# A change to a kernel

A Trainium2 kernel in raw Bass. Each change is traced through the code before it is run; then its result is given, and at the end why.

## The inputs

From the reference program:

~~~python
kernel_name = 'mk_flamingo_gated_d2_seqx_r8_b441f3'
~~~

The reference program's inputs, by name, type and shape:

~~~text
x: float32 [64, 128, 128]
ctx_1024: float32 [64, 77, 128]
mask_Bx1xSxS2_if1: int32 [64, 1, 128, 77]
mask_BxS2_ff1: float32 [64, 77]
g_xattn: float32 [2]
g_ffn: float32 [2]
L0_xattn_Wv: float32 [128, 128]
L0_xattn_Wk: float32 [128, 128]
L0_xattn_Wq: float32 [128, 128]
L0_xattn_Wo: float32 [128, 128]
L0_xattn_bo: float32 [128]
L0_ffn_router_w: float32 [128, 8]
L0_ffn_up_w: float32 [8, 128, 512]
L0_ffn_down_w: float32 [8, 512, 128]
L1_xattn_Wq: float32 [128, 128]
L1_xattn_bq: float32 [128]
L1_xattn_Wk: float32 [128, 128]
L1_xattn_bk: float32 [128]
L1_xattn_Wv: float32 [128, 128]
L1_xattn_bv: float32 [128]
L1_xattn_Wo: float32 [128, 128]
L1_xattn_bo: float32 [128]
L1_ffn_rw1: float32 [128, 512]
L1_ffn_rb1: float32 [512]
L1_ffn_rw2: float32 [512, 8]
L1_ffn_rb2: float32 [8]
L1_ffn_W1: float32 [8, 128, 512]
L1_ffn_b1: float32 [8, 512]
L1_ffn_W2: float32 [8, 512, 128]
L1_ffn_b2: float32 [8, 128]
~~~

## The kernel

This version passes the check below. Parts that the changes do not touch are left out, as marked.

~~~python
from contextlib import ExitStack
import numpy as np
import concourse.bass as bass
from concourse import mybir
F32 = mybir.dt.float32
F16 = mybir.dt.float16
BF16 = mybir.dt.bfloat16
I32 = mybir.dt.int32
ALU = mybir.AluOpType
ACT = mybir.ActivationFunctionType
AX = mybir.AxisListType.X
B, S, D = 64, 128, 128
K2 = 77
H, HD = 16, 8
G = 4
E, HID = 8, 512
C = HID // 128
TB = 4
# ... lines 19 to 24 stand in the diff
EPS = 1e-5
BQ, BK, BV, BO1, BO0, B2, RB2 = 0, 512, 1024, 1152, 1280, 1408, 1408 + E * D
NBIAS = RB2 + E
C_ID, C_NQ, C_NK, C_SEL, C_UP, C_LOW, C_HALF, C_EPS = 0, 128, 129, 130, 133, 197, 261, 265
NCONST = C_EPS + TB
def wait(eng, sem, value):
    if isinstance(value, int) and value <= 0:
        return
    eng.wait_ge(sem, value)
def loaded(i, p):
    return 8 * (i - p) + 16
def flamingo(nc, x, ctx_in, mask0, mask1, gates_in, consts, wq, wk, wv, wo, biases, rw0, up, down, rw1, rw2, b1, rb1, out):
    with ExitStack() as ctx:
        def sb(name, shape, dt):
            return ctx.enter_context(nc.sbuf_tensor(name, shape, dt))
        def sem(name):
            return ctx.enter_context(nc.semaphore(name))
        made = {}
        def shared_sem(name):
            if name not in made:
                made[name] = sem(name)
            return made[name]
        x_all = sb("x_all", [128, B, D], F32)
        cst = sb("cst", [128, NCONST], F32)
        ident_bf = sb("ident_bf", [128, 128], BF16)
        ones_all = sb("ones_all", [128, 128], BF16)
        ones_bf = ones_all[0:3, :]
        tg = sb("tg", [128, 4], F32)
# ... lines 53 to 56 left out
        bias_bf = sb("bias_bf", [3, NBIAS], BF16)
# ... lines 58 to 64 left out
        rw0_hl = sb("rw0_hl", [128, 2, E], F16)
        rw1_hl = sb("rw1_hl", [128, 2, HID], F16)
        rw2_hl = sb("rw2_hl", [128, 2, C, E], F16)
# ... lines 68 to 73 left out
        xn = sb("xn", [128, 2, D], F32)
# ... lines 75 to 79 left out
        v_s = sb("v_s", [K2, 2, H, 32], F32)
        mx = sb("mx", [128, H], F32)
        sd = sb("sd", [128, 4, G, K2], F32)
        NP, NPT = H * K2, H * 128
        shared = sb("shared", [128, max(NP + NPT, 2 * C * TOK)], F32)
        p_s = shared[:, 0:NP].rearrange("q (j g k) -> q j g k", j=4, g=G)
        pt_s = shared[0:K2, NP:NP + NPT].rearrange("k (j g q) -> k j g q", j=4, g=G)
# ... lines 87 to 93 stand in the diff
        h32 = sb("h32", [128, C, TOK], F32)
        h_hl = shared[:, 0:2 * C * TOK].bitcast(F16).rearrange("p (a t c n) -> p a t c n", a=2, t=2, c=C)
        lg = sb("lg", [128, TB, E], F32)
        cmp_a = sb("cmp_a", [128, TB, E, E], F32)
        cmp_b = sb("cmp_b", [128, TB, E, E], F32)
        rank = sb("rank", [128, TB, E], F32)
        lmax = sb("lmax", [128, TB], F32)
        lsum = sb("lsum", [128, TB], F32)
        gate = sb("gate", [128, B, E], F32)
        ps_s = ctx.enter_context(nc.psum_tensor("ps_s", [128, 4, 512], F32))
        ps_a = ctx.enter_context(nc.psum_tensor("ps_a", [128, 512], F32))
        ps_b = ctx.enter_context(nc.psum_tensor("ps_b", [128, 512], F32))
        ps_6 = ctx.enter_context(nc.psum_tensor("ps_6", [128, 512], F32))
        ps_7 = ctx.enter_context(nc.psum_tensor("ps_7", [128, 512], F32))
        ident = cst[:, C_ID:C_ID + 128]
# ... lines 109 to 112 left out
        progs = {k: [] for k in ("sp", "act", "dve", "pool", "pe")}
        def setup_sp(sp):
            sp.dma_start(cst[:, :], consts).then_inc(m["setup_ld"], 16)
            sp.dma_start(tg[:, :], gates_in.partition_broadcast(128)).then_inc(m["setup_ld"], 16)
# ... lines 117 to 130 left out
        rb1_f = small_w[:, o:o + C]
# ... lines 132 to 149 left out
        def setup_dve(dve):
# ... lines 151 to 157 left out
            nc.vector.tensor_scalar(wq_s[:, :, :, :], wq_s[:, :, :, :], float(INV), None, ALU.mult).then_inc(m["const_ok"], 1)
# ... lines 159 to 180 left out
            sp.wait_ge(m["const_ok"], NCONST_OK)
            for k in range(3):
                sp.dma_start(pen1[k:k + 1, :, :], pen_parts[:, k, :]).then_inc(m["pen_moved"], 16)
        def attention(layer):
            o = layer * B
            n = ("x_ld0", "x_ld1", "ctx_ld0", "ctx_ld1", "mask_ld0", "mask_ld1", "pen", "st1", "st2", "st3", "st4", "xn", "xct", "xct_ev", "q", "q_hi", "q_st",
                 "kv", "v_ev", "k_hi", "k_st", "s", "mx", "sd", "p", "pt0", "pt1", "pt2", "pt3", "pe0", "pe1", "pe2", "pe3",
# ... lines 188 to 195 stand in the diff
                    sp.dma_start(x_all[:, bass.ds(i - o, 1), :], x[bass.ds(i - o, 1), :, :].rearrange("b s d -> s b d")).then_inc(s[f"x_ld{p}"], 16)
                wait(sp, s["xct"], xct_of(i - 2))
                sp.dma_start(ctx_s[:, p, :], ctx_in[bass.ds(i - o, 1), :, :].rearrange("b s d -> s (b d)")).then_inc(s[f"ctx_ld{p}"], 16)
                if layer == 0:
                    wait(sp, s["pen"], i - 1)
                    sp.dma_start(mask_s[:, p, :], mask0[bass.ds(i - o, 1), 0, :, :].rearrange("b s k -> s (b k)")).then_inc(s[f"mask_ld{p}"], 16)
            def sp_prog(sp):
# ... lines 203 to 209 stand in the diff
                    pen_sp(sp)
                with sp.Fori(o + 2, o + B - 1, 2) as i:
                    load(sp, i, 0)
                    load(sp, i + 1, 1)
            def pool_batch(pool, i, p):
                if layer == 0:
                    wait(pool, s[f"mask_ld{p}"], loaded(i, p))
                    wait(pool, s["s"], i - 1)
                wait(pool, s["st2"], i + 1)
                nc.gpsimd.tensor_tensor(rstd[:, p, :], mv[:, p, 1:2], cst[:, C_EPS:C_EPS + 1], ALU.add).then_inc(s["st3"], 1)
                if layer == 0:
# ... lines 221 to 234 stand in the diff
                pe.wait_ge(s[f"ctx_ld{p}"], loaded(i, p))
                nc.tensor.transpose(ps_7[:, 128:256], xn[:, p, :], ident)
                return nc.tensor.transpose(ps_7[:, 256:256 + K2], ctx_s[:, p, :], ident[0:K2, 0:K2])
            def prob_transposes(j, sem_):
                ps = (ps_a, ps_b)[j % 2]
# ... lines 240 to 249 stand in the diff
                        o_ = ps_6[:, g * 128:(g + 1) * 128]
                        mm = nc.tensor.matmul(o_, wq_s[:, layer, g, :], xc_t[:, p, 128:256], start=True, stop=layer == 0)
                        if layer:
                            mm = nc.tensor.matmul(o_, bias_bf[:, BQ + g * 128:BQ + (g + 1) * 128], ones_bf[:, :], start=False, stop=True)
                    mm.then_inc(s["q"], 1)
                if tail:
                    pe.wait_ge(s["pe2"], t + 1)
                    pe.wait_ge(s["pe3"], t + 1)
                    for g in range(G):
                        for j in range(4):
# ... lines 260 to 266 stand in the diff
                        nc.tensor.matmul(o_, wk_s[:, layer, g, :], xc_t[:, p, 256:256 + K2], start=True, stop=layer == 0)
                        if layer:
                            nc.tensor.matmul(o_, bias_bf[:, BK + g * 128:BK + (g + 1) * 128], ones_bf[:, 0:K2], start=False, stop=True)
                    o_ = ps_6[0:K2, G * K2:G * K2 + 128]
                    mm = nc.tensor.matmul(o_, xc_t[:, p, 256:256 + K2], wv_s[:, layer, :], start=True, stop=layer == 0)
                    if layer:
                        mm = nc.tensor.matmul(o_, ones_bf[:, 0:K2], bias_bf[:, BV:BV + 128], start=False, stop=True)
                    mm.then_inc(s["kv"], 1)
                if tail:
                    pe.wait_ge(s["u_ev"], t + 1)
                    wait(pe, s["x_new"], t)
                    for g in range(G):
                        mm = nc.tensor.transpose(ps_7[:, g * 128:(g + 1) * 128], u_s[:, g, :], ident)
                    mm.then_inc(s["ut"], 1)
                if mid:
                    pe.wait_ge(s["p"], k + 1)
# ... lines 283 to 302 stand in the diff
                            nc.tensor.matmul(o_, ident_bf[:, :], pen0[:, p:p + 1, :].broadcast_to([128, G, K2]), start=True, stop=True)
                        else:
                            nc.tensor.matmul(o_, ones_all[:, :], pen1[:, bass.ds(i - o, 1), :].broadcast_to([128, G, K2]), start=True, stop=True)
                    for g in range(G):
                        for j in range(4):
                            r = 32 * j
                            mm = nc.tensor.matmul(ps_s[:, j, g * K2:(g + 1) * K2], q_st[r:r + 32, g, :], k_st[r:r + 32, g, :],
                                                  start=False, stop=True, skip_group_check=True)
                    mm.then_inc(s["s"], 1)
                if tail:
                    pe.wait_ge(s["xct_ev"], xct_of(i + 1))
                    nc.tensor.matmul(ps_7[:, 0:128], xc_t[:, q, 0:128], wo_s[:, layer, :], start=True, stop=False)
                    bo = BO1 if layer else BO0
                    nc.tensor.matmul(ps_7[:, 0:128], ones_bf[:, :], bias_bf[:, bo:bo + 128], start=False, stop=True).then_inc(s["o"], 1)
                if mid:
# ... lines 318 to 333 stand in the diff
                    pe.wait_ge(m["const_ok"], NCONST_OK)
# ... lines 335 to 368 stand in the diff
                    nc.scalar.activation(pt_s[:, j, :, :].rearrange("k g q -> k (g q)"), ps[0:K2, :], ACT.Copy).then_inc(s[f"pe{j}"], 1)
# ... lines 370 to 388 stand in the diff
                if layer == 0:
                    wait(dve, s[f"x_ld{p}"], loaded(i, p))
                wait(dve, s["xn"], i - 1)
                nc.vector.bn_stats(stats[:, p, :], xb).then_inc(s["st1"], 1)
            def norm_aggregate(p):
                nc.vector.bn_aggr(mv[:, p, :], stats[:, p, :]).then_inc(s["st2"], 1)
            def normalise(dve, i, p, n):
                wait(dve, s["st1"], n)
                wait(dve, s["st4"], i + 1)
# ... lines 398 to 420 stand in the diff
                    nc.vector.reciprocal(rden[:, :], ut[:, :, HD]).then_inc(s["rden"], 1)
# ... lines 422 to 453 stand in the diff
            progs["pe"].append(pe_prog)
            progs["act"].append(act_prog)
# ... lines 456 to 592 stand in the diff
        def experts(layer):
            o = layer * NBLK
            n = ("w_ld", "w_hi", "w_lo", "up", "h_ev", "h_hi", "h_lo", "y", "x_new")
            s = {k: shared_sem("f_" + k) for k in n}
            ups = [shared_sem(f"f_up{c}") for c in range(C)]
# ... lines 598 to 607 stand in the diff
            def split_weights(act, dve):
                for k, dst in enumerate((up_hl[:, :, :, :], down_hl[:, :, :, :, :].rearrange("p t e c d -> p t e (c d)"))):
                    if act is not None:
                        act.wait_ge(s["w_ld"], 16 * (2 * layer + k + 1))
                        nc.scalar.activation(dst[:, 0], stage[:, :, :], ACT.Copy).then_inc(s["w_hi"], 1)
                    else:
                        dve.wait_ge(s["w_hi"], 2 * layer + k + 1)
                        nc.vector.tensor_tensor(dst[:, 1], stage[:, :, :], dst[:, 0], ALU.subtract).then_inc(s["w_lo"], 1)
            def pe_prog(pe):
                pe.wait_ge(m["phase_end"], base)
                pe.wait_ge(s["w_lo"], 2 * layer + 2)
                def up_products(i, e, u):
                    for c in range(C):
                        wait(pe, evs[c], u)
                        for k, (a, w) in enumerate(((0, 0), (1, 0), (0, 1))):
                            mm = nc.tensor.matmul(ps_s[:, c, :], up_hl[:, w, e, c * 128:(c + 1) * 128],
                                                  xt_hl[:, a, bass.ds((i - o) * TOK, TOK)], start=k == 0, stop=k == 2)
                        mm.then_inc(ups[c], 1)
                def down_products(e, u):
                    ps = (ps_a, ps_b)[e % 2]
                    pe.wait_ge(los[C - 1], u + 1)
                    wait(pe, s["x_new"], u - 1)
# ... lines 630 to 658 left out
            def act_prog(act):
                act.wait_ge(m["phase_end"], base)
                split_weights(act, None)
                with act.Fori(o, o + NBLK) as i:
                    for e in range(E):
                        u = i * E + e
                        for c in range(C):
                            act.wait_ge(ups[c], u + 1)
                            act.wait_ge(los[c], u)
                            if layer:
                                nc.scalar.activation(h32[:, c, :], ps_s[:, c, :], ACT.Relu, bias=b1_f[:, e, c:c + 1]).then_inc(evs[c], 1)
                            else:
                                nc.scalar.activation(h32[:, c, :], ps_s[:, c, :], ACT.Gelu_apprx_tanh).then_inc(evs[c], 1)
                phase_end(act)
            def pool_prog(pool):
                pool.wait_ge(m["phase_end"], base)
                phase_end(pool)
            def dve_prog(dve):
                dve.wait_ge(m["phase_end"], base)
                split_weights(None, dve)
                def hidden(e, u):
                    for c in range(C):
                        dve.wait_ge(evs[c], u + 1)
                        if c == 0:
                            wait(dve, s["y"], u - 1)
                        nc.vector.tensor_copy(h_hl[:, e % 2, 0, c, :], h32[:, c, :]).then_inc(his[c], 1)
                        dve.wait_ge(his[c], u + 1)
                        nc.vector.tensor_tensor(h_hl[:, e % 2, 1, c, :], h32[:, c, :], h_hl[:, e % 2, 0, c, :], ALU.subtract).then_inc(los[c], 1)
                def residual(i, e, u):
                    ps = (ps_a, ps_b)[e % 2]
                    dve.wait_ge(s["y"], u + 1)
                    wait(dve, s["x_new"], u)
                    for b in range(TB):
                        xb = x_all[:, bass.ds((i - o) * TB + b, 1), :].rearrange("s b d -> s (b d)")
                        gb = gate[:, bass.ds((i - o) * TB + b, 1), e:e + 1].rearrange("s b e -> s (b e)")
                        ins = nc.vector.scalar_tensor_tensor(xb, ps[:, b * 128:(b + 1) * 128], gb, xb, ALU.mult, ALU.add)
                    ins.then_inc(s["x_new"], 1)
                hidden(0, o * E)
                for e in range(E):
                    hidden((e + 1) % 2, o * E + e + 1)
                    residual(o, e, o * E + e)
                with dve.Fori(o + 1, o + NBLK - 1) as i:
                    for e in range(E):
                        hidden((e + 1) % 2, i * E + e + 1)
                        residual(i, e, i * E + e)
                i = o + NBLK - 1
                for e in range(E):
                    if e < E - 1:
                        hidden((e + 1) % 2, i * E + e + 1)
                    residual(i, e, i * E + e)
                phase_end(dve)
            progs["sp"].append(sp_prog)
            progs["pool"].append(pool_prog)
            progs["pe"].append(pe_prog)
            progs["act"].append(act_prog)
# ... lines 714 to 723 stand in the diff
        @block.sync
        def _(sp):
            for f in progs["sp"]:
                f(sp)
            store(sp)
        @block.gpsimd
# ... lines 730 to 756 left out
        both = [stack(a[f"L{l}_xattn_{name}"], G).T.reshape(D, G, 128) for l in range(2)]
# ... lines 758 to 760 left out
    bias = np.concatenate([
        stack(a["L1_xattn_bq"], 0), stack(a["L1_xattn_bk"], 0), a["L1_xattn_bv"], a["L1_xattn_bo"], a["L0_xattn_bo"],
        a["L1_ffn_b2"].reshape(-1), a["L1_ffn_rb2"]])
# ... lines 764 to 792 left out
~~~

## The check

Each version is built for the chip and then run in the instruction-level simulator with its race detector on. The run must end, and the outputs must be finite and agree with the reference within bounds. A version can fail by a data race, a semaphore race, a deadlock, NaN or inf, wrong values, a read of memory that it has not written, or a refusal by the build. The simulator fills memory that was never written with NaN and refuses most reads of bytes that still belong to an earlier tile.

## Change 1, to the kernel above

~~~diff
--- before.py
+++ after.py
@@ -19,6 +19,7 @@
 NBLK = B // TB
 TOK = TB * S
 TOPK = (4, 2)
+FREE = 320
 INV = 1.0 / np.sqrt(np.float32(HD))
 PEN0 = float(-1e20 * INV)
 FMIN = float(np.finfo(np.float32).min)
@@ -87,7 +88,8 @@
         u_s = sb("u_s", [128, G, 128], F32)
         rden = sb("rden", [128, H], F32)
         an = sb("an", [128, H, HD], F32)
-        xn4 = sb("xn4", [128, 2, TB, D], F32)
+        xn4 = sb("xn4", [128, TB, D], F32)
+        hr_hl = sb("hr_hl", [128, 2, C, 128], F16)
         wide = sb("wide", [128, B * S], F32)
         xt_hl = wide[:, :].bitcast(F16).rearrange("p (a n) -> p a n", a=2)
         bias_f = wide[0:3, 0:3 * NBIAS].rearrange("p (a n) -> p a n", a=3)
@@ -188,8 +190,27 @@
                  "u", "u_ev", "ut", "rden", "an", "o", "x_new")
             s = {k: shared_sem("a_" + k) for k in n}
             neg_q, neg_k = cst[:, C_NQ:C_NQ + 1], cst[:, C_NK:C_NK + 1]
+            CHAIN = 3 if layer else 1
+            rn = ("st", "st2", "st3", "st4", "xn", "xt", "hi", "lo", "hid", "h_ev", "h_hi", "h_lo", "l", "lg", "lmax", "sub", "exp",
+                  "cmp", "cmq", "cms", "rank", "sel", "prod", "sum", "rec", "gate")
+            z = {k: shared_sem("r_" + k) for k in rn}
+            OR = layer * NBLK
             def xct_of(i):
                 return i + 1 + 3 * layer
+            def on(i):
+                return not isinstance(i, int) or o <= i < o + B
+            def block_on(r):
+                return not isinstance(r, int) or OR <= r < OR + NBLK
+            def steps(eng, f):
+                for r in (0, 1):
+                    for b in range(TB):
+                        f(eng, OR + r, b)
+                with eng.Fori(OR + 2, OR + NBLK - 1) as r:
+                    for b in range(TB):
+                        f(eng, r, b)
+                for r in (NBLK - 1, NBLK, NBLK + 1):
+                    for b in range(TB):
+                        f(eng, OR + r, b)
             def load(sp, i, p):
                 if layer == 0:
                     wait(sp, s["st1"], i - 1)
@@ -203,7 +224,7 @@
                 if layer == 0:
                     setup_sp(sp)
                 else:
-                    sp.wait_ge(m["phase_end"], 3 * 4)
+                    sp.wait_ge(m["phase_end"], 2 * 4)
                 load(sp, o, 0)
                 load(sp, o + 1, 1)
                 if layer == 0:
@@ -221,14 +242,22 @@
                     nc.gpsimd.tensor_scalar(pen0[:, p, :], mask_s[:, p, :], 0, PEN0, ALU.is_equal, ALU.mult).then_inc(s["pen"], 1)
                 wait(pool, s["st3"], i + 1)
                 nc.gpsimd.tensor_tensor(rstd[:, p, :], rstd[:, p, :], cst[:, C_HALF:C_HALF + 1], ALU.pow).then_inc(s["st4"], 1)
+            def pool_step(pool, r, b):
+                i = r * TB + b
+                if b == 2 and block_on(r - 1):
+                    R = r - 1
+                    pool.wait_ge(z["st2"], R + 1)
+                    nc.gpsimd.tensor_tensor(rs4[:, :, 0], mv4[:, :, 1], cst[:, C_EPS:C_EPS + TB], ALU.add).then_inc(z["st3"], 1)
+                    pool.wait_ge(z["st3"], R + 1)
+                    nc.gpsimd.tensor_tensor(rs4[:, :, 0], rs4[:, :, 0], cst[:, C_HALF:C_HALF + TB], ALU.pow).then_inc(z["st4"], 1)
+                if on(i + 2):
+                    pool_batch(pool, i + 2, b % 2)
             def pool_prog(pool):
                 if layer == 0:
                     setup_pool(pool)
                 pool_batch(pool, o, 0)
                 pool_batch(pool, o + 1, 1)
-                with pool.Fori(o + 2, o + B - 1, 2) as i:
-                    pool_batch(pool, i, 0)
-                    pool_batch(pool, i + 1, 1)
+                steps(pool, pool_step)
                 phase_end(pool)
             def next_transposes(pe, i, p):
                 pe.wait_ge(s["xn"], i + 1)
@@ -240,10 +269,44 @@
                 for g in range(G):
                     mm = nc.tensor.transpose(ps[0:K2, g * 128:(g + 1) * 128], p_s[:, j, g, :], ident)
                 mm.then_inc(sem_, 1)
-            def front(pe, i, p, mid, tail):
+            def token_transposes(pe, R):
+                pe.wait_ge(z["xn"], R + 1)
+                if layer:
+                    wait(pe, z["h_ev"], R * TB - o)
+                for b in range(TB):
+                    mm = nc.tensor.transpose(ps_s[:, b, FREE:FREE + 128], xn4[:, b, :], ident)
+                mm.then_inc(z["xt"], 1)
+            def router_hidden(pe, R, b):
+                if b == 0:
+                    pe.wait_ge(z["hi"], R + 1)
+                    pe.wait_ge(z["lo"], R + 1)
+                else:
+                    pe.wait_ge(z["h_ev"], R * TB - o + b)
+                for c in range(C):
+                    for k, (a, w) in enumerate(((0, 0), (1, 0), (0, 1))):
+                        mm = nc.tensor.matmul(ps_s[:, c, FREE:FREE + 128], rw1_hl[:, w, c * 128:(c + 1) * 128],
+                                              xt_hl[:, a, bass.ds((R - OR) * TOK + b * 128, 128)], start=k == 0, stop=k == 2)
+                mm.then_inc(z["hid"], 1)
+            def router_logits(pe, R, b):
+                o_ = ps_s[:, 0, FREE + 128 + b * E:FREE + 128 + (b + 1) * E]
+                if layer == 0:
+                    for k, (a, w) in enumerate(((0, 0), (0, 1), (1, 0))):
+                        mm = nc.tensor.matmul(o_, xt_hl[:, a, bass.ds((R - OR) * TOK + b * 128, 128)], rw0_hl[:, w, :],
+                                              start=k == 0, stop=k == 2)
+                else:
+                    pe.wait_ge(z["h_lo"], R * TB - o + b + 1)
+                    nc.tensor.matmul(o_, ones_bf[:, :], bias_bf[:, RB2:RB2 + E], start=True, stop=False)
+                    for c in range(C):
+                        for k, (a, w) in enumerate(((0, 0), (0, 1), (1, 0))):
+                            mm = nc.tensor.matmul(o_, hr_hl[:, a, c, :], rw2_hl[:, w, c, :], start=False, stop=c == C - 1 and k == 2)
+                mm.then_inc(z["l"], 1)
+            def pe_step(pe, r, b):
+                i = r * TB + b
+                p = b % 2
                 q = 1 - p
                 k, t = i - 1, i - 2
-                if front_on(i):
+                mid, tail = on(k), on(t)
+                if on(i):
                     pe.wait_ge(s["xct_ev"], xct_of(i))
                     wait(pe, s["k_st"], i)
                     for g in range(G):
@@ -260,7 +323,13 @@
                             mm = nc.tensor.matmul(ps_a[32 * j:32 * j + 32, g * 128:(g + 1) * 128], v_s[:, p, 4 * g + j, :],
                                                   pt_s[:, j, g, :], start=True, stop=True)
                     mm.then_inc(s["u"], 1)
-                if front_on(i):
+                if b == 3 and block_on(r - 1):
+                    wait(pe, s["sd"], min(i, o + B) if isinstance(i, int) else i)
+                    token_transposes(pe, r - 1)
+                if layer and b < 3 and block_on(r - 2):
+                    wait(pe, s["sd"], min(i, o + B) if isinstance(i, int) else i)
+                    router_hidden(pe, r - 2, b + 1)
+                if on(i):
                     pe.wait_ge(s["q_st"], i + 1)
                     for g in range(G):
                         o_ = ps_6[:, g * K2:(g + 1) * K2]
@@ -283,20 +352,40 @@
                     prob_transposes(0, s["pt0"])
                     wait(pe, s["pe3"], k)
                     prob_transposes(1, s["pt1"])
+                if layer and block_on(r - 2):
+                    if b < 3:
+                        pe.wait_ge(z["h_ev"], (r - 2) * TB - o + b + 2)
+                    router_logits(pe, r - 2, b)
+                if layer and b == 3 and block_on(r - 1):
+                    if block_on(r - 2):
+                        pe.wait_ge(z["lg"], r - 1)
+                    router_hidden(pe, r - 1, 0)
+                if not layer and b == 0 and block_on(r - 2):
+                    pe.wait_ge(z["hi"], r - 1)
+                    pe.wait_ge(z["lo"], r - 1)
+                    for b_ in range(TB):
+                        router_logits(pe, r - 2, b_)
                 if tail:
                     pe.wait_ge(s["an"], t + 1)
                     mm = nc.tensor.transpose(ps_7[:, 0:128], an[:, :, :].rearrange("q h d -> q (h d)"), ident)
-                if front_on(i + 1):
+                if on(i + 1):
                     if not tail:
                         pe.wait_ge(s["xct_ev"], xct_of(i))
                     mm = next_transposes(pe, i + 1, q)
-                if tail or front_on(i + 1):
+                if tail or on(i + 1):
                     mm.then_inc(s["xct"], 1)
-                if front_on(i):
+                if on(i):
                     pe.wait_ge(s["k_st"], i + 1)
                     if layer == 0:
                         pe.wait_ge(s["pen"], i + 1)
                     wait(pe, s["sd"], i)
+                    if b == CHAIN and block_on(r - 2):
+                        pe.wait_ge(z["lg"], r - 1)
+                    if b == 3 and block_on(r - 1):
+                        if layer:
+                            pe.wait_ge(z["h_ev"], (r - 1) * TB - o + 1)
+                        else:
+                            pe.wait_ge(z["lo"], r)
                     for j in range(4):
                         o_ = ps_s[:, j, 0:G * K2].rearrange("q (g k) -> q g k", g=G)
                         if layer == 0:
@@ -318,16 +407,6 @@
                     for j in (2, 3):
                         pe.wait_ge(s[f"pe{j - 2}"], k + 1)
                         prob_transposes(j, s[f"pt{j}"])
-            def front_on(i):
-                return not isinstance(i, int) or i < o + B
-            def steps(eng, f):
-                for i in range(4):
-                    f(eng, o + i, i % 2, i > 0, i > 1)
-                with eng.Fori(o + 4, o + B - 3, 2) as i:
-                    f(eng, i, 0, True, True)
-                    f(eng, i + 1, 1, True, True)
-                for i in range(B - 2, B + 2):
-                    f(eng, o + i, i % 2, i < B + 1, True)
             def pe_prog(pe):
                 if layer == 0:
                     pe.wait_ge(m["setup_ld"], NLD)
@@ -335,34 +414,49 @@
                     pe.wait_ge(m["bias_ok"], BIAS_STEPS)
                 else:
                     pe.wait_ge(m["pen_moved"], 48)
-                    pe.wait_ge(m["phase_end"], 3 * 4)
+                    pe.wait_ge(m["phase_end"], 2 * 4)
                 next_transposes(pe, o, 0).then_inc(s["xct"], 1)
-                steps(pe, front)
+                steps(pe, pe_step)
                 phase_end(pe)
             def evacuate_transposes(act, i, p, first, last):
                 act.wait_ge(s["xct"], xct_of(i))
                 nc.scalar.activation(xc_t[:, p, first:last], ps_7[:, first:last], ACT.Copy).then_inc(s["xct_ev"], 1)
-            def act_batch(act, i, p, mid, tail):
+            def router_relu(act, R, b):
+                act.wait_ge(z["hid"], R * TB - o + b + 1)
+                wait(act, z["h_lo"], R * TB - o + b)
+                for c in range(C):
+                    ins = nc.scalar.activation(h32[:, c, 0:128], ps_s[:, c, FREE:FREE + 128], ACT.Relu, bias=rb1_f[:, c:c + 1])
+                ins.then_inc(z["h_ev"], 1)
+            def act_step(act, r, b):
+                i = r * TB + b
+                p = b % 2
                 q = 1 - p
                 k, t = i - 1, i - 2
-                if front_on(i):
+                mid, tail = on(k), on(t)
+                if on(i):
                     act.wait_ge(s["q"], i + 1)
                     wait(act, s["q_st"], i)
                     nc.scalar.activation(q_hi[:, :, :].rearrange("p g q -> p (g q)"), ps_6[:, :], ACT.Copy).then_inc(s["q_hi"], 1)
                 if tail:
                     act.wait_ge(s["u"], t + 1)
                     nc.scalar.activation(u_s[:, :, :].rearrange("p g q -> p (g q)"), ps_a[:, :], ACT.Copy).then_inc(s["u_ev"], 1)
+                if b == 3 and block_on(r - 1):
+                    act.wait_ge(z["xt"], r)
+                    nc.scalar.activation(xt_hl[:, 0, bass.ds((r - 1 - OR) * TOK, TOK)].rearrange("d (b s) -> d b s", b=TB),
+                                         ps_s[:, :, FREE:FREE + 128], ACT.Copy).then_inc(z["hi"], 1)
                 if mid:
                     act.wait_ge(s["sd"], k + 1)
                     wait(act, s["pt3"], k)
                     nc.scalar.activation(p_s[:, :, :, :].rearrange("q j g k -> q (j g k)"), sd[:, :, :, :].rearrange("q j g k -> q (j g k)"),
                                          ACT.Exp).then_inc(s["p"], 1)
-                if front_on(i):
+                if on(i):
                     act.wait_ge(s["kv"], i + 1)
                     nc.scalar.activation(v_s[:, p, :, 0:HD], ps_6[0:K2, G * K2:G * K2 + 128].rearrange("k (h d) -> k h d", h=H),
                                          ACT.Copy).then_inc(s["v_ev"], 1)
                     wait(act, s["k_st"], i)
                     nc.scalar.activation(k_hi[:, :, :].rearrange("p g k -> p (g k)"), ps_6[:, 0:G * K2], ACT.Copy).then_inc(s["k_hi"], 1)
+                if layer and b < 3 and block_on(r - 2):
+                    router_relu(act, r - 2, b + 1)
                 def evacuate(j):
                     act.wait_ge(s[f"pt{j}"], k + 1)
                     ps = (ps_a, ps_b)[j % 2]
@@ -370,19 +464,25 @@
                 if mid:
                     evacuate(0)
                     evacuate(1)
-                if tail or front_on(i + 1):
-                    evacuate_transposes(act, i + 1, q, 0 if tail else 128, 256 + K2 if front_on(i + 1) else 128)
+                if tail or on(i + 1):
+                    evacuate_transposes(act, i + 1, q, 0 if tail else 128, 256 + K2 if on(i + 1) else 128)
+                if layer and b == 3 and block_on(r - 1):
+                    router_relu(act, r - 1, 0)
                 if mid:
                     evacuate(2)
+                if b == CHAIN and block_on(r - 2):
+                    act.wait_ge(z["sub"], r - 1)
+                    nc.scalar.activation(lg[:, :, :], lg[:, :, :], ACT.Exp).then_inc(z["exp"], 1)
+                if mid:
                     evacuate(3)
             def act_prog(act):
                 if layer == 0:
                     setup_act(act)
                     act.wait_ge(m["const_ok"], NCONST_OK)
                 else:
-                    act.wait_ge(m["phase_end"], 3 * 4)
+                    act.wait_ge(m["phase_end"], 2 * 4)
                 evacuate_transposes(act, o, 0, 128, 256 + K2)
-                steps(act, act_batch)
+                steps(act, act_step)
                 phase_end(act)
             def norm_stats(dve, i, p):
                 xb = x_all[:, bass.ds(i - o, 1), :].rearrange("s b d -> s (b d)")
@@ -398,23 +498,86 @@
                 wait(dve, s["xct"], xct_of(i - 2))
                 nc.vector.tensor_scalar(xn[:, p, :], x_all[:, bass.ds(i - o, 1), :].rearrange("s b d -> s (b d)"), mv[:, p, 0:1], rstd[:, p, :],
                                         ALU.subtract, ALU.mult).then_inc(s["xn"], 1)
-            def dve_batch(dve, i, p, mid, tail):
+            def router_pick(dve, R):
+                dve.wait_ge(z["l"], (R - OR) * 4 + 4 + 4 * OR)
+                nc.vector.tensor_copy(lg[:, :, :].rearrange("p b e -> p (b e)"), ps_s[:, 0, FREE + 128:FREE + 128 + TB * E]).then_inc(z["lg"], 1)
+                dve.wait_ge(z["lg"], R + 1)
+                mine = lg[:, :, :].unsqueeze(3).broadcast_to([128, TB, E, E])
+                other = lg[:, :, :].unsqueeze(2).broadcast_to([128, TB, E, E])
+                for b in range(TB):
+                    nc.vector.tensor_tensor(cmp_a[:, b], other[:, b], mine[:, b], ALU.is_gt)
+                    ins = nc.vector.tensor_tensor(cmp_b[:, b], other[:, b], mine[:, b], ALU.is_equal)
+                ins.then_inc(z["cmp"], 1)
+                nc.vector.tensor_reduce(lmax[:, :], lg[:, :, :], AX, ALU.max).then_inc(z["lmax"], 1)
+                dve.wait_ge(z["lmax"], R + 1)
+                nc.vector.tensor_tensor(lg[:, :, :], lg[:, :, :], lmax[:, :].unsqueeze(2).broadcast_to([128, TB, E]), ALU.subtract).then_inc(z["sub"], 1)
+                dve.wait_ge(z["cmp"], R + 1)
+                low = cst[:, C_LOW:C_LOW + 64].rearrange("p (a b) -> p a b", a=E)
+                for b in range(TB):
+                    ins = nc.vector.tensor_tensor(cmp_b[:, b], cmp_b[:, b], low, ALU.mult)
+                ins.then_inc(z["cmq"], 1)
+                dve.wait_ge(z["cmq"], R + 1)
+                nc.vector.tensor_tensor(cmp_a[:, :, :, :], cmp_a[:, :, :, :], cmp_b[:, :, :, :], ALU.add).then_inc(z["cms"], 1)
+                dve.wait_ge(z["cms"], R + 1)
+                nc.vector.tensor_reduce(rank[:, :, :], cmp_a[:, :, :, :], AX, ALU.add).then_inc(z["rank"], 1)
+                dve.wait_ge(z["rank"], R + 1)
+                nc.vector.tensor_scalar(rank[:, :, :], rank[:, :, :], float(TOPK[layer]), None, ALU.is_lt).then_inc(z["sel"], 1)
+            def router_gates(dve, R):
+                dve.wait_ge(z["sel"], R + 1)
+                dve.wait_ge(z["exp"], R + 1)
+                nc.vector.tensor_tensor(lg[:, :, :], lg[:, :, :], rank[:, :, :], ALU.mult).then_inc(z["prod"], 1)
+                dve.wait_ge(z["prod"], R + 1)
+                nc.vector.tensor_reduce(lsum[:, :], lg[:, :, :], AX, ALU.add).then_inc(z["sum"], 1)
+                dve.wait_ge(z["sum"], R + 1)
+                nc.vector.reciprocal(lsum[:, :], lsum[:, :]).then_inc(z["rec"], 1)
+                dve.wait_ge(z["rec"], R + 1)
+                nc.vector.scalar_tensor_tensor(gate[:, bass.ds((R - OR) * TB, TB), :], lg[:, :, :], tg[:, 2 + layer:3 + layer],
+                                               lsum[:, :].unsqueeze(2).broadcast_to([128, TB, E]), ALU.mult, ALU.mult).then_inc(z["gate"], 1)
+            def router_split(dve, R, b):
+                dve.wait_ge(z["h_ev"], R * TB - o + b + 1)
+                wait(dve, z["l"], R * TB + b)
+                nc.vector.tensor_copy(hr_hl[:, 0], h32[:, :, 0:128]).then_inc(z["h_hi"], 1)
+                dve.wait_ge(z["h_hi"], R * TB - o + b + 1)
+                nc.vector.tensor_tensor(hr_hl[:, 1], h32[:, :, 0:128], hr_hl[:, 0], ALU.subtract).then_inc(z["h_lo"], 1)
+            def token_rows(R, b):
+                return x_all[:, bass.ds((R - OR) * TB + b, 1), :].rearrange("s b d -> s (b d)")
+            def dve_step(dve, r, b):
+                i = r * TB + b
+                p = b % 2
                 q = 1 - p
                 t = i - 2
-                if front_on(i):
+                tail = on(t)
+                if on(i):
                     dve.wait_ge(s["q_hi"], i + 1)
                     nc.vector.scalar_tensor_tensor(q_st[:, :, :].rearrange("p g q -> p (g q)"), q_hi[:, :, :].rearrange("p g q -> p (g q)"), neg_q,
                                                    ps_6[:, :], ALU.mult, ALU.add).then_inc(s["q_st"], 1)
-                if front_on(i + 2):
+                if b == 2 and block_on(r - 1):
+                    dve.wait_ge(s["x_new"], t)
+                    for b_ in range(TB):
+                        ins = nc.vector.bn_stats(st4[:, b_, :], token_rows(r - 1, b_))
+                    ins.then_inc(z["st"], 1)
+                if on(i + 2):
                     norm_stats(dve, i + 2, p)
-                if front_on(i + 1):
-                    normalise(dve, i + 1, q, i + 3 if front_on(i + 2) else 0)
-                if front_on(i + 2):
+                if on(i + 1):
+                    normalise(dve, i + 1, q, i + 3 if on(i + 2) else 0)
+                if on(i + 2):
                     norm_aggregate(p)
-                if front_on(i):
+                if layer and block_on(r - 2):
+                    router_split(dve, r - 2, b)
+                if on(i):
                     dve.wait_ge(s["k_hi"], i + 1)
                     nc.vector.scalar_tensor_tensor(k_st[:, :, :].rearrange("p g k -> p (g k)"), k_hi[:, :, :].rearrange("p g k -> p (g k)"), neg_k,
                                                    ps_6[:, 0:G * K2], ALU.mult, ALU.add).then_inc(s["k_st"], 1)
+                if b == 2 and block_on(r - 1):
+                    dve.wait_ge(z["st"], r)
+                    nc.vector.memset(lmax[:, :], 0.0)
+                    for b_ in range(TB):
+                        ins = nc.vector.bn_aggr(mv4[:, b_, :], st4[:, b_, :])
+                    ins.then_inc(z["st2"], 1)
+                if b == 3 and block_on(r - 1):
+                    dve.wait_ge(z["hi"], r)
+                    xt = xt_hl[:, :, bass.ds((r - 1 - OR) * TOK, TOK)].rearrange("d a (b s) -> d a b s", b=TB)
+                    nc.vector.tensor_tensor(xt[:, 1], ps_s[:, :, FREE:FREE + 128], xt[:, 0], ALU.subtract).then_inc(z["lo"], 1)
                 if tail:
                     dve.wait_ge(s["ut"], t + 1)
                     ut = ps_7[:, :].rearrange("q (h r) -> q h r", r=32)
@@ -422,32 +585,41 @@
                     dve.wait_ge(s["rden"], t + 1)
                     nc.vector.tensor_tensor(an[:, :, :], ut[:, :, 0:HD], rden[:, :].unsqueeze(2).broadcast_to([128, H, HD]),
                                             ALU.mult).then_inc(s["an"], 1)
+                if b == CHAIN and block_on(r - 2):
+                    router_pick(dve, r - 2)
                 sc = ps_s[:, :, 0:G * K2].rearrange("q j (g k) -> q j g k", g=G)
-                if front_on(i):
+                if on(i):
                     dve.wait_ge(s["s"], i + 1)
                     nc.vector.tensor_reduce(mx[:, :].rearrange("q (j g) -> q j g", j=4), sc, AX, ALU.max).then_inc(s["mx"], 1)
                 if tail:
                     dve.wait_ge(s["o"], t + 1)
                     xb = x_all[:, bass.ds(t - o, 1), :].rearrange("s b d -> s (b d)")
                     nc.vector.scalar_tensor_tensor(xb, ps_7[:, 0:128], tg[:, layer:layer + 1], xb, ALU.mult, ALU.add).then_inc(s["x_new"], 1)
-                if front_on(i):
+                if b == 2 and block_on(r - 1):
+                    dve.wait_ge(z["st4"], r)
+                    for b_ in range(TB):
+                        ins = nc.vector.tensor_scalar(xn4[:, b_, :], token_rows(r - 1, b_), mv4[:, b_, 0:1], rs4[:, b_, :], ALU.subtract, ALU.mult)
+                    ins.then_inc(z["xn"], 1)
+                if on(i):
                     dve.wait_ge(s["mx"], i + 1)
                     wait(dve, s["p"], i)
                     nc.vector.tensor_tensor(sd[:, :, :, :], sc, mx[:, :].rearrange("q (j g) -> q j g", j=4).unsqueeze(3).broadcast_to([128, 4, G, K2]),
                                             ALU.subtract).then_inc(s["sd"], 1)
+                if b == CHAIN and block_on(r - 2):
+                    router_gates(dve, r - 2)
             def dve_prog(dve):
                 if layer == 0:
                     setup_dve(dve)
                     dve.wait_ge(m["const_ok"], NCONST_OK)
                 else:
-                    dve.wait_ge(m["phase_end"], 3 * 4)
+                    dve.wait_ge(m["phase_end"], 2 * 4)
                 norm_stats(dve, o, 0)
                 norm_stats(dve, o + 1, 1)
                 dve.wait_ge(s["st1"], o + 2)
                 norm_aggregate(0)
                 norm_aggregate(1)
                 normalise(dve, o, 0, 0)
-                steps(dve, dve_batch)
+                steps(dve, dve_step)
                 phase_end(dve)
             progs["sp"].append(sp_prog)
             progs["pool"].append(pool_prog)
@@ -456,137 +628,6 @@
             progs["dve"].append(dve_prog)
         def phase_end(eng):
             eng.drain().then_inc(m["phase_end"], 1)
-        def router(layer):
-            o = layer * NBLK
-            n = ("st", "st2", "st3", "st4", "xn", "xt", "hi", "lo", "h", "h_ev", "h_hi", "h_lo", "l", "lg", "lmax", "sub", "exp",
-                 "cmp", "cmq", "cms", "cmt", "rank", "sel", "prod", "sum", "rec", "gate")
-            s = {k: shared_sem("r_" + k) for k in n}
-            base = (1 + 3 * layer) * 4 if layer == 0 else 4 * 4
-            def pool_prog(pool):
-                pool.wait_ge(m["phase_end"], base)
-                with pool.Fori(o, o + NBLK) as i:
-                    pool.wait_ge(s["st2"], i + 1)
-                    nc.gpsimd.tensor_tensor(rs4[:, :, 0], mv4[:, :, 1], cst[:, C_EPS:C_EPS + TB], ALU.add).then_inc(s["st3"], 1)
-                    pool.wait_ge(s["st3"], i + 1)
-                    nc.gpsimd.tensor_tensor(rs4[:, :, 0], rs4[:, :, 0], cst[:, C_HALF:C_HALF + TB], ALU.pow).then_inc(s["st4"], 1)
-                phase_end(pool)
-            def pe_prog(pe):
-                pe.wait_ge(m["phase_end"], base)
-                with pe.Fori(o, o + NBLK) as i:
-                    pe.wait_ge(s["xn"], i + 1)
-                    pe.wait_ge(s["lo"], i)
-                    for b in range(TB):
-                        mm = nc.tensor.transpose(ps_6[:, b * 128:(b + 1) * 128], xn4[:, 0, b, :], ident)
-                    mm.then_inc(s["xt"], 1)
-                    pe.wait_ge(s["hi"], i + 1)
-                    pe.wait_ge(s["lo"], i + 1)
-                    if layer == 0:
-                        pe.wait_ge(s["lg"], i)
-                        for b in range(TB):
-                            for k, (a, w) in enumerate(((0, 0), (0, 1), (1, 0))):
-                                mm = nc.tensor.matmul(ps_7[:, b * E:(b + 1) * E], xt_hl[:, a, bass.ds((i - o) * TOK + b * 128, 128)],
-                                                      rw0_hl[:, w, :], start=k == 0, stop=k == 2)
-                        mm.then_inc(s["l"], 1)
-                    else:
-                        pe.wait_ge(s["h_ev"], i - o)
-                        for c in range(C):
-                            for k, (a, w) in enumerate(((0, 0), (1, 0), (0, 1))):
-                                mm = nc.tensor.matmul(ps_s[:, c, :], rw1_hl[:, w, c * 128:(c + 1) * 128],
-                                                      xt_hl[:, a, bass.ds((i - o) * TOK, TOK)], start=k == 0, stop=k == 2)
-                        mm.then_inc(s["h"], 1)
-                        pe.wait_ge(s["h_lo"], i - o + 1)
-                        pe.wait_ge(s["lg"], i)
-                        for b in range(TB):
-                            o_ = ps_7[:, b * E:(b + 1) * E]
-                            nc.tensor.matmul(o_, ones_bf[:, :], bias_bf[:, RB2:RB2 + E], start=True, stop=False)
-                            for c in range(C):
-                                for k, (a, w) in enumerate(((0, 0), (0, 1), (1, 0))):
-                                    mm = nc.tensor.matmul(o_, h_hl[:, 0, a, c, b * 128:(b + 1) * 128], rw2_hl[:, w, c, :],
-                                                          start=False, stop=c == C - 1 and k == 2)
-                        mm.then_inc(s["l"], 1)
-                phase_end(pe)
-            def act_prog(act):
-                act.wait_ge(m["phase_end"], base)
-                with act.Fori(o, o + NBLK) as i:
-                    act.wait_ge(s["xt"], i + 1)
-                    nc.scalar.activation(xt_hl[:, 0, bass.ds((i - o) * TOK, TOK)], ps_6[:, :], ACT.Copy).then_inc(s["hi"], 1)
-                    if layer:
-                        act.wait_ge(s["h"], i - o + 1)
-                        act.wait_ge(s["h_lo"], i - o)
-                        for c in range(C):
-                            ins = nc.scalar.activation(h32[:, c, :], ps_s[:, c, :], ACT.Relu, bias=rb1_f[:, c:c + 1])
-                        ins.then_inc(s["h_ev"], 1)
-                    act.wait_ge(s["sub"], i + 1)
-                    nc.scalar.activation(lg[:, :, :], lg[:, :, :], ACT.Exp).then_inc(s["exp"], 1)
-                phase_end(act)
-            def dve_prog(dve):
-                dve.wait_ge(m["phase_end"], base)
-                up_tri = cst[:, C_UP:C_UP + 64].rearrange("p (a b) -> p a b", a=E).unsqueeze(1).broadcast_to([128, TB, E, E])
-                with dve.Fori(o, o + NBLK) as i:
-                    dve.wait_ge(s["xn"], i)
-                    for b in range(TB):
-                        xb = x_all[:, bass.ds((i - o) * TB + b, 1), :].rearrange("s b d -> s (b d)")
-                        ins = nc.vector.bn_stats(st4[:, b, :], xb)
-                    ins.then_inc(s["st"], 1)
-                    dve.wait_ge(s["st"], i + 1)
-                    nc.vector.memset(lmax[:, :], 0.0)
-                    for b in range(TB):
-                        ins = nc.vector.bn_aggr(mv4[:, b, :], st4[:, b, :])
-                    ins.then_inc(s["st2"], 1)
-                    dve.wait_ge(s["st4"], i + 1)
-                    dve.wait_ge(s["xt"], i)
-                    for b in range(TB):
-                        xb = x_all[:, bass.ds((i - o) * TB + b, 1), :].rearrange("s b d -> s (b d)")
-                        ins = nc.vector.tensor_scalar(xn4[:, 0, b, :], xb, mv4[:, b, 0:1], rs4[:, b, :], ALU.subtract, ALU.mult)
-                    ins.then_inc(s["xn"], 1)
-                    dve.wait_ge(s["hi"], i + 1)
-                    nc.vector.tensor_tensor(xt_hl[:, 1, bass.ds((i - o) * TOK, TOK)], ps_6[:, :], xt_hl[:, 0, bass.ds((i - o) * TOK, TOK)],
-                                            ALU.subtract).then_inc(s["lo"], 1)
-                    if layer:
-                        dve.wait_ge(s["h_ev"], i - o + 1)
-                        dve.wait_ge(s["l"], i)
-                        nc.vector.tensor_copy(h_hl[:, 0, 0], h32[:, :, :]).then_inc(s["h_hi"], 1)
-                        dve.wait_ge(s["h_hi"], i - o + 1)
-                        nc.vector.tensor_tensor(h_hl[:, 0, 1], h32[:, :, :], h_hl[:, 0, 0], ALU.subtract).then_inc(s["h_lo"], 1)
-                    dve.wait_ge(s["l"], i + 1)
-                    dve.wait_ge(s["gate"], i)
-                    nc.vector.tensor_copy(lg[:, :, :].rearrange("p b e -> p (b e)"), ps_7[:, 0:TB * E]).then_inc(s["lg"], 1)
-                    dve.wait_ge(s["lg"], i + 1)
-                    mine = lg[:, :, :].unsqueeze(3).broadcast_to([128, TB, E, E])
-                    other = lg[:, :, :].unsqueeze(2).broadcast_to([128, TB, E, E])
-                    for b in range(TB):
-                        nc.vector.tensor_tensor(cmp_a[:, b], other[:, b], mine[:, b], ALU.is_gt)
-                        ins = nc.vector.tensor_tensor(cmp_b[:, b], other[:, b], mine[:, b], ALU.is_equal)
-                    ins.then_inc(s["cmp"], 1)
-                    nc.vector.tensor_reduce(lmax[:, :], lg[:, :, :], AX, ALU.max).then_inc(s["lmax"], 1)
-                    dve.wait_ge(s["cmp"], i + 1)
-                    low = cst[:, C_LOW:C_LOW + 64].rearrange("p (a b) -> p a b", a=E)
-                    for b in range(TB):
-                        ins = nc.vector.tensor_tensor(cmp_b[:, b], cmp_b[:, b], low, ALU.mult)
-                    ins.then_inc(s["cmq"], 1)
-                    dve.wait_ge(s["cmq"], i + 1)
-                    nc.vector.tensor_tensor(cmp_a[:, :, :, :], cmp_a[:, :, :, :], cmp_b[:, :, :, :], ALU.add).then_inc(s["cms"], 1)
-                    dve.wait_ge(s["cms"], i + 1)
-                    nc.vector.tensor_reduce(rank[:, :, :], cmp_a[:, :, :, :], AX, ALU.add).then_inc(s["rank"], 1)
-                    dve.wait_ge(s["lmax"], i + 1)
-                    nc.vector.tensor_tensor(lg[:, :, :], lg[:, :, :], lmax[:, :].unsqueeze(2).broadcast_to([128, TB, E]), ALU.subtract).then_inc(s["sub"], 1)
-                    dve.wait_ge(s["rank"], i + 1)
-                    nc.vector.tensor_scalar(rank[:, :, :], rank[:, :, :], float(TOPK[layer]), None, ALU.is_lt).then_inc(s["sel"], 1)
-                    dve.wait_ge(s["sel"], i + 1)
-                    dve.wait_ge(s["exp"], i + 1)
-                    nc.vector.tensor_tensor(lg[:, :, :], lg[:, :, :], rank[:, :, :], ALU.mult).then_inc(s["prod"], 1)
-                    dve.wait_ge(s["prod"], i + 1)
-                    nc.vector.tensor_reduce(lsum[:, :], lg[:, :, :], AX, ALU.add).then_inc(s["sum"], 1)
-                    dve.wait_ge(s["sum"], i + 1)
-                    nc.vector.reciprocal(lsum[:, :], lsum[:, :]).then_inc(s["rec"], 1)
-                    dve.wait_ge(s["rec"], i + 1)
-                    nc.vector.scalar_tensor_tensor(gate[:, bass.ds((i - o) * TB, TB), :], lg[:, :, :], tg[:, 2 + layer:3 + layer],
-                                                   lsum[:, :].unsqueeze(2).broadcast_to([128, TB, E]), ALU.mult, ALU.mult).then_inc(s["gate"], 1)
-                phase_end(dve)
-            progs["pool"].append(pool_prog)
-            progs["pe"].append(pe_prog)
-            progs["act"].append(act_prog)
-            progs["dve"].append(dve_prog)
         st4 = sb("st4", [128, TB, 6], F32)
         mv4 = sb("mv4", [128, TB, 2], F32)
         rs4 = sb("rs4", [128, TB, 1], F32)
@@ -598,10 +639,10 @@
             evs = [shared_sem(f"f_ev{c}") for c in range(C)]
             his = [shared_sem(f"f_hi{c}") for c in range(C)]
             los = [shared_sem(f"f_lo{c}") for c in range(C)]
-            base = (2 + 3 * layer) * 4
+            base = (1 + 2 * layer) * 4
             def sp_prog(sp):
                 if layer:
-                    sp.wait_ge(m["phase_end"], 3 * 4)
+                    sp.wait_ge(m["phase_end"], 2 * 4)
                 sp.dma_start(stage[:, :, :], up[layer]).then_inc(s["w_ld"], 16)
                 sp.wait_ge(s["w_lo"], 2 * layer + 1)
                 sp.dma_start(stage[:, :, :], down[layer]).then_inc(s["w_ld"], 16)
@@ -714,10 +755,9 @@
             progs["dve"].append(dve_prog)
         for layer in range(2):
             attention(layer)
-            router(layer)
             experts(layer)
         def store(sp):
-            sp.wait_ge(m["phase_end"], 6 * 4)
+            sp.wait_ge(m["phase_end"], 4 * 4)
             for k in range(8):
                 sp.dma_start(out[k * 8:(k + 1) * 8].rearrange("b s d -> s b d"), x_all[:, k * 8:(k + 1) * 8, :]).then_inc(m["out_st"], 16)
             sp.wait_ge(m["out_st"], 128)
~~~

### Trace

1. Hunks in order.
 - `FREE = 320` is added. `xn4` shrinks to [128, TB, D] and `hr_hl` [128, 2, C, 128] F16 is new.
 - New helpers `on`, `block_on` and `steps` walk blocks r = OR..OR+17 with four b each. The `z` semaphores take over the router names.
 - The sp start becomes 2*4. `pool_step` carries rs4/mv4.
 - PE gains token transposes and hidden products in `ps_s[:, :, 320:448]` (banks 0-3), and logits in bank 0 columns 448-479.
 - PE score waits are extended. ACT gains hi, relu and Exp. DVE gains stats, split, lo, pick and gates.
 - `router` is deleted. The phase counts become 1+2*layer, 2*4 and 4*4.

2. Space. The old `xn4` was 2·4·128·4 = 4096 B per partition and the new one is 2048. `hr_hl` is 2·4·128·2 = 2048. Growth is zero.

3. Phases. Four engines each drain once per phase. The order is attention 0 (4), experts 0 (8), attention 1 (12), experts 1 (16). The waits are base 4, 8, base 12 and 16, so they agree.

4. Does `xt_hl` inside `wide` overwrite `bias_f` too early, now that layer 0 attention writes it? ACT's hi waits on `z["xt"]`, from PE, which waited on `bias_ok` BIAS_STEPS at its start. DVE's lo waits on hi. The bias split code is left out, but its count is met first.

5. Counters. In layer 0, `z["l"]` gains 4 per block; pick for R=0 wants 4 and for R=15 wants 64. In layer 1, R=16 wants 0+4+64 = 68, that is, 64 carried plus 4. `h_ev` counts (R-16)*4+b+1 and matches relu's order. For R=16, `router_split` waits on l at 64+b, the logits of b-1, so `hr_hl` is not overwritten early.

6. Stats timing. At r=1, b=2, i=6, t=4, DVE waits on x_new >= 4, so batches 0-3 are final before bn_stats of block 0. Pool's z work waits on st2 and DVE's `xn4` write waits on st4. Overwriting `xn4` follows lo, hence hi, hence xt of the block before.

7. Removed waits in pick. The subtract now follows the `lmax` wait, and the compares that read `lg` were issued before that reduce on DVE's strict FIFO. The lost `gate` wait on the `lg` copy has a whole block of waited DVE work in between. No value is lost there.

8. Accumulation bits. The Trainium skill's PSUM page says that a first matmul clears the whole bank's bits. Router groups each finish before the penalty matmuls open the score group, and no router matmul falls between penalty and score in PE order. Logits already written keep their data when b+1 clears the bits.

9. Deadlock? At layer 1, b=3, PE waits on lg r-1. DVE's pick needs lo, ut and the logits, all issued earlier by PE. Relu(r-1, 0) follows evacuate_transposes on ACT; PE feeds that before its h_ev wait ahead of the scores. Exp waits on sub, which does not need ACT's later work. Gates come after sd. No cycle appears.

10. Bank sharing in `ps_s`, layer 0. Token transposes at b=3 wait on sd >= i, so DVE has finished batch i-1's scores. Scores then wait on lo r. Logits at b=0 follow `s["p"]` >= k+1, which implies sd of k. Scores at b=1 wait on lg. At r=16 that lg wait is skipped since on(i) is false, yet the transposes of block 15 wait on `z["xn"]` 16, which DVE issues after pick. Ordered.

11. Layer 1, b<3. Hidden b+1 waits on sd, relu reads, and the logits wait on `h_ev` ... + b + 2, so relu is out of bank 0 before logits write it. That closes these three sub-steps.

12. Layer 1, b=3 has no such wait: `if b < 3: pe.wait_ge(z["h_ev"], ...)` is skipped. PE order at b=3 is token_transposes(r-1) into banks 0-3, kv, ut, the p wait, prob_transposes 0 and 1, then `router_logits(pe, r - 2, 3)` into bank 0 columns 472-479. Is anything still reading bank 0 then? ACT's hi and DVE's lo for block r-1 read `ps_s[:, :, FREE:FREE + 128]`, bank 0 included.

13. Against hi: ACT issues hi before its Exp, and PE's wait on `s["p"]` k+1 covers it in the middle trips. Against lo: the only router wait is `z["h_lo"]` R*TB - o + 4, from `router_split(dve, r - 2, 3)`. DVE issues that split before k_st, and lo comes after k_st. So h_lo does not show that lo is done. The wait on lo r stands in `router_hidden(pe, r - 1, 0)`, after the logits. The lg wait is also after. Nothing orders the logits of r-2, b=3 with lo of r-1.

14. Run r=18 (i=75). h_lo reaches 4 early, p reaches 75, and PE does eight transposes and then writes logits. Meanwhile ACT does v_ev and k_hi, DVE does k_st and then lo over 4×128 columns. Overlap is open.

15. Run the last one, r=32, b=3, i=131, k=130. `mid` is false, so the p wait is gone as well. PE issues token_transposes(31), then waits only on h_lo of block 30, b=3, and writes bank 0 logits. ACT starts hi on bank 0 as soon as xt rises. DVE's split runs right after its xn work, beside those transposes. The PE write is unordered with both the ACT read and the DVE read.

16. The bytes differ (320-447 against 472-479), but bank and quadrants are the same. By the PSUM page, TensorE writing while VectorE or ScalarE reads one bank and quadrant collides even at disjoint columns. Everywhere else the code fences such pairs.

17. Remaining places: engine and memory rules hold for the new operands. Pool touches only SBUF, relu's bias is SBUF, and the `hr_hl` writes are F16 in SBUF.

18. Ranking: the unordered bank 0 access in layer 1 at b=3 is the only fault found. It recurs in every block from r=18 to r=32. The forecast is a PSUM bank conflict reported as a race; values would otherwise come out right.

Verdict before the run: it fails with a data race (chance of passing: 23 in 100).

### Result

The version failed with a data race.

~~~text
PsumBankConflict: PSUM bank conflict (core 0): DVE READ(ps_s) and the earlier PE WRITE(ps_s) both use PSUM bank 0, partitions 0-31, and nothing orders them: the earlier instruction is PE instruction #13379 and engine DVE is only synchronized with PE instructions through #13354.
Prior Instruction I-9310 :  PE Matmult out=[dt.float32@ps_s_set+472:[[2048, 128], [1, 8]]] in=[dt.float16@rw2_hl_set+24:[[64, 128], [1, 8]], dt.float16@hr_hl_set+896:[[1024, 128], [1, 128]]] start_tensor_calc=False stop_tensor_calc=True tile_size=(128, 128) tile_position=(0, 0)  update:S[r_l]++1
Current Instruction I-3635 : DVE TensorTensor out=[dt.float16@wide_set:R[DVE_tmp_3646][[16384, 128], [1, 512]]] in=[dt.float32@ps_s_set+320:[[2048, 128], [512, 4], [1, 128]], dt.float16@wide_set:R[DVE_tmp_3640][[16384, 128], [1, 512]]] op=AluOpType.subtract  update:S[r_lo]++1
~~~

## Trying a fix

Steps 12, 13 and 15 found it: PE #13379 ends the 25-matmul logits group at ps_s+472, b=3; DVE's `lo` reads from +320, synchronized only through #13354, directly before that group. PE must wait for `lo` r before those logits; DVE's `lo` already waits for `hi`.

~~~diff
--- before.py
+++ after.py
@@ -356,4 +356,6 @@
                     if b < 3:
                         pe.wait_ge(z["h_ev"], (r - 2) * TB - o + b + 2)
+                    elif block_on(r - 1):
+                        pe.wait_ge(z["lo"], r)
                     router_logits(pe, r - 2, b)
                 if layer and b == 3 and block_on(r - 1):
~~~

Block r-1 raises `lo` to r, so the wait puts both bank 0 readers before the logits. DVE reaches `lo` after k_st and before its ut wait, and PE has already issued kv and the transposes, so no cycle appears. At r=33 `block_on(r - 1)` is false and no `lo` is pending. The other bank 0 accesses, recounted in both layers, are fenced; a hidden second fault is the remaining risk. Chance of passing: 88 in 100.

The patched version passed the check.

The pass confirms that the wait orders DVE's `lo` read before the logits; it does not test ACT's read alone, and nothing was run on a chip. It cures the fault and gives up the overlap of those logits with `lo`. False is "the 25-matmul logits group": it has 1 + 4·3 = 13. So #13354 is not "directly before that group"; the numbers fit the last `kv` product, with 4 `ut` and 8 probability transposes between.

## Why change 1 failed

The deciding rule is the PSUM page's in the Trainium skill: TensorE writing while VectorE reads the same bank and quadrant conflicts, even at disjoint columns. The removed router put its transposes in `ps_6` and its logits in `ps_7`, and PE waited on lo `i + 1` before the logits. By the page, an actual overlap on a chip raises `PSUM_COLLISION` and mostly corrupts the read (not run).

The trace in hindsight. Steps 12 and 13 decided it: the skipped `h_ev` wait, and `h_lo` rising before lo. The recounts hold: columns 472-479, i = 75 and `h_lo` 4 at r = 18, i = 131 and k = 130 at r = 32, `z["l"]` 68 for R = 16.

Step 9 is false where it says "lo, ut and the logits, all issued earlier by PE": lo is a DVE subtract, and PE issues only the transposes it reads. Its finding of no cycle stands. Step 10 is too wide where it says that the layer 0 logits at b=0 follow `s["p"]` >= k+1: at r = 17, k = 67 is off and that wait is skipped. The scores are still covered there by the `sd` wait of 64 before the transposes at r = 16.

The first result settles the DVE side. The unordered ACT read that step 15 adds at r = 32 was not reported. The patched version does not have it, because its new wait on lo also runs there and lo waits on hi.

Step 4 rested partly on left-out bias code.

To carry over. When products move into spare columns of PSUM banks that other engines read, list every reader of each bank and quadrant. For each read that comes before the write, check that the writer waits on a semaphore incremented by that very read, by a later compute instruction or a later drain on its queue, or by an instruction ordered after it through another wait, as lo is after hi here. A count from an earlier instruction on the reader's queue, like `h_lo` here, does not order that read.
